# A change to a kernel

A Trainium2 kernel in Tile. Each change is traced through the code before it is run; then its result is given, and at the end why.

## The inputs

From the reference program:

~~~python
kernel_name = 'mk_recurrent_d1_jaxref_r4_cca3bb'
_drawn_inputs = setup_inputs
def setup_inputs(seed: int=0):
    np.random.seed(seed)
    _w = jnp.asarray
    def _L0_attn_setup():
        import jax, jax.numpy as jnp
        import numpy as np
        BATCH, SEQ, D_MODEL, N_HEADS, D_HEAD = (2, 512, 512, 16, 128)
        ATTN_SCALE = np.sqrt(D_HEAD).astype(np.float32)
        IGNORE = jnp.float32(-100000.0)
        key = jax.random.key(seed)
        ks = jax.random.split(key, 5)
        init = 1.0 / np.sqrt(D_MODEL)
        return {'x': jax.random.normal(ks[0], (BATCH, SEQ, D_MODEL), jnp.float32), 'W_Q': jax.random.normal(ks[1], (N_HEADS, D_MODEL, D_HEAD), jnp.float32) * init, 'W_K': jax.random.normal(ks[2], (N_HEADS, D_MODEL, D_HEAD), jnp.float32) * init, 'W_V': jax.random.normal(ks[3], (N_HEADS, D_MODEL, D_HEAD), jnp.float32) * init, 'W_O': jax.random.normal(ks[4], (N_HEADS, D_HEAD, D_MODEL), jnp.float32) * init, 'b_Q': jnp.zeros((N_HEADS, D_HEAD), jnp.float32), 'b_K': jnp.zeros((N_HEADS, D_HEAD), jnp.float32), 'b_V': jnp.zeros((N_HEADS, D_HEAD), jnp.float32), 'b_O': jnp.zeros((D_MODEL,), jnp.float32)}
    _L0_attn_in = _L0_attn_setup()
    def _L0_ffn_setup():
        import jax, jax.numpy as jnp
        import numpy as np
        HIDDEN = 512
        INTER = 1408
        B, S = (2, 512)
        def _ternary(key, shape):
            return jax.random.randint(key, shape, -1, 2).astype(jnp.float32)
        key = jax.random.key(seed)
        ks = jax.random.split(key, 7)
        x = jax.random.normal(ks[0], (B, S, HIDDEN), dtype=jnp.float32)
        gate_w = _ternary(ks[1], (INTER, HIDDEN))
        up_w = _ternary(ks[2], (INTER, HIDDEN))
        down_w = _ternary(ks[3], (HIDDEN, INTER))
        gate_s = jax.random.uniform(ks[4], (INTER,), minval=0.01, maxval=0.1, dtype=jnp.float32)
        up_s = jax.random.uniform(ks[5], (INTER,), minval=0.01, maxval=0.1, dtype=jnp.float32)
        down_s = jax.random.uniform(ks[6], (HIDDEN,), minval=0.01, maxval=0.1, dtype=jnp.float32)
        return {'x': x, 'gate_w': gate_w, 'up_w': up_w, 'down_w': down_w, 'gate_s': gate_s, 'up_s': up_s, 'down_s': down_s}
    _L0_ffn_in = _L0_ffn_setup()
    _d = {'L0_attn_x': _L0_attn_in['x'], 'L0_attn_W_Q': _L0_attn_in['W_Q'], 'L0_attn_W_K': _L0_attn_in['W_K'], 'L0_attn_W_V': _L0_attn_in['W_V'], 'L0_attn_W_O': _L0_attn_in['W_O'], 'L0_attn_b_Q': _L0_attn_in['b_Q'], 'L0_attn_b_K': _L0_attn_in['b_K'], 'L0_attn_b_V': _L0_attn_in['b_V'], 'L0_attn_b_O': _L0_attn_in['b_O'], 'L0_ffn_gate_w': _L0_ffn_in['gate_w'], 'L0_ffn_up_w': _L0_ffn_in['up_w'], 'L0_ffn_down_w': _L0_ffn_in['down_w'], 'L0_ffn_gate_s': _L0_ffn_in['gate_s'], 'L0_ffn_up_s': _L0_ffn_in['up_s'], 'L0_ffn_down_s': _L0_ffn_in['down_s']}
    _x0 = _d['L0_attn_x']
    _d['L0_attn_x'] = jax.random.normal(jax.random.fold_in(jax.random.key(seed), 1), (4, 512, 512), dtype=_x0.dtype)
    del _x0
    return _d
def setup_inputs(seed=0):
    import zlib
    import numpy as np
    out = dict(_drawn_inputs(seed))
    spreads = {'L0_attn_b_Q': (0.0, 0.315),
     'L0_attn_b_K': (0.0, 0.8),
     'L0_attn_b_V': (0.0, 0.1),
     'L0_attn_b_O': (0.0, 0.1)}
    factors = {}
    for name, (base, spread) in spreads.items():
        noise = np.random.default_rng([zlib.crc32(name.encode()), seed]).standard_normal(out[name].shape)
        drawn = base * np.exp(spread * noise) if base else spread * noise
        out[name] = jnp.asarray(drawn.astype(out[name].dtype))
    for name, factor in factors.items():
        out[name] = (out[name] * factor).astype(out[name].dtype)
    return out
~~~

## The kernel

This version passes the check below. Parts that the changes do not touch are left out, as marked.

~~~python
import math
from contextlib import ExitStack
import concourse.bass as bass
import concourse.tile as tile
from concourse import mybir
from concourse.bass import ts
from concourse.masks import make_causal_mask, make_identity
from concourse._compat import with_exitstack
F32 = mybir.dt.float32
F32R = mybir.dt.float32r
I32 = mybir.dt.int32
AF = mybir.ActivationFunctionType
ALU = mybir.AluOpType
AX = mybir.AxisListType
PSUM = bass.MemoryType.PSUM
P = 128
HG = 2
IGNORE = -100000.0
EPS = 1e-5
BIG = 3.0e38
WARM = 20
LINGER = 8
LOW_BITS = (1 << 12) - 1
class Split:
    def __init__(self, hi, lo):
        self.hi, self.lo = hi, lo
    def __getitem__(self, at):
        return Split(self.hi[at], self.lo[at])
    @property
    def hi32(self):
        return self.hi.bitcast(F32)
# ... lines 32 to 47 left out
):
    nc = tc.nc
    B, S, D = x.shape
    H, E = w_o.shape[0], w_o.shape[1]
    NF = gate_w.shape[0]
    ND = D // P
    NT = S // P
    NG = H // HG
    SCALE = 1.0 / math.sqrt(E)
    const = ctx.enter_context(tc.tile_pool(name="const", bufs=1))
    keep = ctx.enter_context(tc.tile_pool(name="keep", bufs=1))
    dram = ctx.enter_context(tc.tile_pool(name="dram", bufs=1, space=bass.MemoryType.DRAM))
    xnT = [
        Split(
            keep.tile([P, ND, S], F32R, name=f"xh{b}", tag=f"xh{b}"),
            keep.tile([P, ND, S], F32R, name=f"xl{b}", tag=f"xl{b}"),
# ... lines 64 to 66 left out
    acc_d = [
        [dram.tile([P, D], F32, name=f"acc{b}_{t}", tag=f"acc{b}_{t}") for t in range(NT)]
        for b in range(B)
    ]
    sum_d = [dram.tile([P, 2 * D], F32, name=f"sum{f}", tag=f"sum{f}") for f in range(NF)]
    def mm3(ps, a, b, first, last):
        nc.tensor.matmul(ps, a.hi, b.lo, start=first, stop=False)
        nc.tensor.matmul(ps, a.hi, b.hi, start=False, stop=False)
        nc.tensor.matmul(ps, a.lo, b.hi, start=False, stop=last)
    def mm3_all(ps, pairs):
        todo = [
            (getattr(a, i), getattr(b, k))
            for i, k in (("hi", "hi"), ("lo", "hi"), ("hi", "lo"))
            for a, b in pairs
        ]
        for n, (l, r) in enumerate(todo):
            nc.tensor.matmul(ps, l, r, start=n == 0, stop=n == len(todo) - 1)
            if side:
                side.pop(0)()
    side = []
    with ExitStack() as at:
        here = at.enter_context(tc.tile_pool(name="here", bufs=1))
        lnp = at.enter_context(tc.tile_pool(name="lnp", bufs=NT))
        small = at.enter_context(tc.tile_pool(name="small", bufs=8))
        rawp = at.enter_context(tc.tile_pool(name="rawp", bufs=4))
        wqkp = at.enter_context(tc.tile_pool(name="wqkp", bufs=2))
        wvop = at.enter_context(tc.tile_pool(name="wvop", bufs=1))
        qkp = at.enter_context(tc.tile_pool(name="qkp", bufs=1))
        vp = at.enter_context(tc.tile_pool(name="vp", bufs=2 * NT))
        pp = at.enter_context(tc.tile_pool(name="pp", bufs=1))
        zp = at.enter_context(tc.tile_pool(name="zp", bufs=HG + 1))
        ap = at.enter_context(tc.tile_pool(name="ap", bufs=4))
        ps_st = at.enter_context(tc.tile_pool(name="ps_st", bufs=3, space=PSUM))
        ps_mm = at.enter_context(tc.tile_pool(name="ps_mm", bufs=5, space=PSUM))
        x_in = {}
        def load_x(b, t):
            xt = lnp.tile([P, D], F32, name="xt", tag="xt")
            nc.sync.dma_start(out=xt, in_=x[b, ts(t, P), :])
            x_in[b, t] = xt
        here.tile([P, 40], F32, name="pad")
        ident = here.tile([P, P], F32, name="ident")
        mask = here.tile([P, S], F32, name="mask")
        eps = here.tile([P, 1], F32, name="eps")
        def load_const(pool, src, shape, name):
            t = pool.tile(shape, F32, name=name)
            nc.gpsimd.dma_start(out=t, in_=src)
            return t
        load_on = [nc.sync]
        def stage(src, name):
            r = rawp.tile([P, D], F32, name=name, tag="raw")
            load_on[0].dma_start(out=r, in_=src)
            return r
        def split_w(dst, raw):
            nc.scalar.copy(dst.hi, raw)
            return lambda on: on.tensor_tensor(dst.lo, raw, dst.hi32, ALU.subtract)
        def flat(s):
            return Split(s.hi.rearrange("p c e -> p (c e)"), s.lo.rearrange("p c e -> p (c e)"))
        def weight(pool, shape, name, tag):
            return Split(
                pool.tile(shape, F32R, name=name + "h", tag=tag + "h"),
                pool.tile(shape, F32R, name=name + "l", tag=tag + "l"),
            )
        wq, wk, wv, wo = {}, {}, {}, {}
        pending = []
        def split_pending(n, on=nc.gpsimd):
            lows = []
            for due, dst, raw in [p for p in pending if p[0] <= n]:
                lows.append(split_w(dst, raw))
                if on is not None:
                    lows[-1](on)
            pending[:] = [p for p in pending if p[0] > n]
            return lows
        def prepare(due, dst, src, name):
            pending.append((due, dst, stage(src, name)))
        def prepare_qk(h, due, due_k=None):
            for d, src, n, when in ((wq, w_q, "wq", due), (wk, w_k, "wk", due_k or due)):
                d[h] = weight(wqkp, [P, ND, E], f"{n}{h}", n)
                prepare(when, flat(d[h]), src[h].rearrange("p c e -> p (c e)"), f"{n}r{h}")
        def prepare_v(g, due):
            both = wvop.tile([P, 2, ND, HG * E], F32R, name=f"wv{g}", tag="wv")
            wv[g] = Split(both[:, 0], both[:, 1])
            wv[g].both = both
            half = ND // 2
            for i in range(2):
                c = slice(i * half, (i + 1) * half)
                src = w_v[g][:, c, :].rearrange("p c e -> p (c e)")
                prepare(due, flat(wv[g][:, c, :]), src, f"wvr{g}_{i}")
        def prepare_o(g, due):
            wo[g] = weight(wvop, [P, HG, D], f"wo{g}", "wo")
            for i in range(HG):
                prepare(due, wo[g][:, i, :], w_o[g * HG + i], f"wor{g}_{i}")
        xn_of, lo_of = {}, {}
        mv_of, ln_of = {}, {}
        def ln_stats(b, tt, only=None, mv=None):
            todo = list(enumerate(tt))
            if only is not None:
                todo = todo[only]
            if mv is None:
                mv = small.tile([P, len(tt), 2], F32, name="mv")
            for k, t in todo:
                st = small.tile([P, 6], F32, name="st")
                nc.vector.bn_stats(out=st, in_=x_in[b, t])
                nc.vector.bn_aggr(out=mv[:, k, :], in_=st)
            mv_of[b, tuple(tt)] = mv
            return mv
        def ln_sd(b, tt):
            mv = mv_of.pop((b, tuple(tt)))
            sd = small.tile([P, len(tt)], F32, name="sd")
            nc.scalar.activation(sd, mv[:, :, 1], AF.Sqrt, bias=eps)
            for k, t in enumerate(tt):
                ln_of[b, t] = mv[:, k, :], sd[:, k : k + 1]
        def table(func, to=None):
            if to is None:
                to = small.tile([P, 1], F32, name="junk")
            nc.scalar.activation(to, eps, func)
        def warm_up(n=WARM):
            junk = ps_st.tile([P, NT, P], F32, name="warm", tag="st")
            for k in range(n):
                nc.tensor.transpose(junk[:, k % NT, :], ident, ident)
        def ln_normalize(b, t):
            xt = x_in.pop((b, t))
            mv, sd = ln_of.pop((b, t))
            rstd = small.tile([P, 1], F32, name="rstd")
            nc.vector.reciprocal(rstd, sd)
            xn = lnp.tile([P, D], F32, name="xn")
            nc.vector.tensor_scalar(xn, xt, mv[:, 0:1], rstd, ALU.subtract, ALU.mult)
            xn_of[b, t] = xn
        def ln_transpose(b, t):
            for step in ln_transposes(b, t):
                step()
        def ln_transposes(b, t):
# ... lines 198 to 201 left out
            def step(c):
                if c == 0:
                    tr.append(pool.tile([P, ND, P], F32, name="tr", tag=tag))
                nc.tensor.transpose(tr[0][:, c, :], xn[:, ts(c, P)], ident)
                if c == ND - 1:
                    nc.scalar.copy(to.hi, tr[0])
                    lo_of[b, t] = lambda: nc.vector.tensor_tensor(
                        to.lo, tr[0], to.hi32, ALU.subtract
                    )
            return [lambda c=c: step(c) for c in range(ND)]
        def ln_low(b, t):
            lo_of.pop((b, t))()
        v_of, v_rest = {}, []
        def project_v(g, b, t):
            v = weight(vp, [P, HG * E], f"v{g}_{b}_{t}", "v")
            if g == 0:
                ps = ps_mm.tile([P, HG * E], F32, name="psv", tag="mm")
# ... lines 219 to 221 left out
            else:
                ps = ps_mm.tile([P, 2, HG * E], F32, name="psv", tag="mm")
# ... lines 224 to 232 left out
                if not v_rest:
                    v_rest.append(lnp.tile([P, D], F32, name="v_rest", tag="xn"))
# ... lines 235 to 239 left out
        def project(b, h, w, bias, name, parts=1):
            both = qkp.tile([P, 2, S], F32R, name=name, tag=name)
            q = Split(both[:, 0, :], both[:, 1, :])
            q.both = both
            for k in range(parts):
                at_ = ts(k, S // parts)
                ps = ps_mm.tile([P, S // parts], F32, name="ps" + name, tag="mm")
# ... lines 247 to 253 left out
        PACK = ((3,), (2,), (1, 0))
        Q = 32
        NQ = P // Q
        NS = NT * (NT + 1) // 2
        row = [t * (t + 1) // 2 * P for t in range(NT)]
        slot = [j * NT - j * (j - 1) // 2 for j in range(NT)]
        def softmax(qT, kT, between):
            p = pp.tile([P, NS * P], F32, name="p", tag="p")
            of = [p[:, row[t] : row[t] + (t + 1) * P] for t in range(NT)]
            nmax = {}
            for pack in PACK:
                sc = ps_st.tile([P, S], F32, name="sc", tag="st")
# ... lines 266 to 277 left out
                for t in pack:
                    n = (t + 1) * P
                    add = mask[:, S - n :]
                    if t == 0:
                        add = small.tile([P, P], F32, name="add", bufs=1)
                        nc.vector.tensor_tensor(add, two[:, P:], mask[:, S - P :], ALU.add)
                    nmax[t] = small.tile([P, 1], F32, name="nmax", bufs=8)
# ... lines 285 to 294 left out
            for pack in PACK:
                for t in pack:
                    tot = small.tile([P, 1], F32, name="tot", bufs=8)
                    rtot = small.tile([P, 1], F32, name="rtot", bufs=8)
# ... lines 299 to 306 left out
        def turn_p(of):
            sq = pp.tile([P, NQ, NS, Q], F32, name="sq", tag="sq")
# ... lines 309 to 320 left out
            by_query = dram.tile([NQ, Q, NQ, NS * Q], F32, name="turn", tag="turn", bufs=2)
# ... lines 322 to 325 left out
            raw = pp.tile([P, NQ, NS * Q], F32, name="ptr", tag="ptr", bufs=2)
# ... lines 327 to 331 left out
        def p_split():
            both = pp.tile([P, 2, NS, P], F32R, name="pt", tag="pt")
            pt = Split(both[:, 0], both[:, 1])
            pt.both = both
            return pt
# ... lines 337 to 341 left out
                def dst(part):
                    return part[:, :, k * Q : (k + half) * Q].rearrange(
                        "p s (b i) -> p b s i", i=Q
                    )
# ... lines 346 to 349 left out
        def transpose_p(of):
            pt = p_split()
            pairs = [(j, t) for j in range(NT) for t in range(j, NT)]
            for s0 in range(0, NS, NT):
                n = min(NT, NS - s0)
                tr = ps_st.tile([P, n, P], F32, name="trp", tag="st")
# ... lines 356 to 362 left out
        def attend(h, pt, vs, joined):
            z = ps_mm.tile([P, NT, P], F32, name="z", tag="mm")
# ... lines 365 to 375 left out
            if joined:
                z2 = ps_mm.tile([P, 2, P], F32, name="z2", tag="mm")
# ... lines 378 to 382 left out
            bias = bv_sb[:, h : h + 1]
            def leave(at_, src):
                nc.scalar.activation(zT.hi[:, at_], src, AF.Identity, bias=bias)
                nc.vector.scalar_tensor_tensor(
                    zT.lo[:, at_], src, bias, zT.hi32[:, at_], ALU.add, ALU.subtract
                )
# ... lines 389 to 392 left out
            rest = small.tile([P, 2, P], F32, name="rest", bufs=1)
# ... lines 394 to 399 left out
        def load_acc(g, b, t, a=None):
            if g > 0:
                if a is None:
                    a = ap.tile([P, D], F32, name="a", tag="a")
                nc.scalar.dma_start(out=a, in_=acc_d[b][t])
                acc_in[b, t] = a
        def project_out(g, b, t, zTs):
            ps = ps_mm.tile([P, D], F32, name="pso", tag="mm")
            for i in range(HG):
                mm3(ps, zTs[i][:, t, :], wo[g][:, i, :], i == 0, i == HG - 1)
            if g == 0:
                a = ap.tile([P, D], F32, name="a", tag="a")
                nc.vector.tensor_tensor(a, ps, bo_bc, ALU.add)
            else:
                a = acc_in.pop((b, t))
                nc.vector.tensor_tensor(a, ps, a, ALU.add)
            nc.sync.dma_start(out=acc_d[b][t], in_=a)
        def small_const():
            t = const.tile([P, 3 * H + 2 * NF], F32, name="consts")
            nc.scalar.dma_start(out=t, in_=consts)
            parts, at_ = [], 0
            for n in (H, H, H, NF, NF):
                parts.append(t[:, at_ : at_ + n])
                at_ += n
            return parts
        bits = here.tile([P, D], I32, name="bits")
        found = []
        def load_look(src, name):
            raw = lnp.tile([P, D], F32, name=name, tag="xt")
            nc.scalar.dma_start(out=raw, in_=src)
            return raw
        def look(*tiles):
            for t in tiles:
                nc.vector.tensor_tensor(bits, bits, t.bitcast(I32), ALU.bitwise_or)
        def chores():
            sums = [lnp.tile([P, D], F32, name=f"sums{k}", tag="xn") for k in range(2)]
# ... lines 436 to 463 left out
        def low_bits():
            nc.vector.tensor_single_scalar(bits, bits, LOW_BITS, ALU.bitwise_and)
            low = here.tile([P, 1], F32, name="low")
            nc.vector.tensor_reduce(low, bits, AX.X, ALU.max)
            return low
        def any_of(low):
            tot = ps_mm.tile([1, 1], F32, name="lows", tag="mm")
            nc.tensor.matmul(tot, low, ones, start=True, stop=True)
            got = const.tile([1, 1], I32, name="inexact")
            nc.vector.tensor_copy(got, tot)
            return got
        with tc.manual_schedule():
# ... lines 476 to 487 left out
            ones = here.tile([P, 1], F32, name="ones")
# ... lines 489 to 538 left out
            def attend_last(before, pt):
                g, b, i = before
                joined = B * HG < heads.index(before) < len(heads) - 3
                zs.setdefault((g, b), []).append(attend(g * HG + i, pt, v_of[g, b], joined))
            for n, (g, b, i) in enumerate(heads):
# ... lines 544 to 553 left out
                def fill(ks):
                    for t in ks:
                        if i == 0 and not (n == 0 and t < 2):
                            project_v(g, b, t)
                        if i == HG - 1 and prev is not None:
                            project_out(*prev, t, zs[prev])
# ... lines 560 to 577 left out
                if nxt is not None:
                    if ln_b is not None and n > 1:
                        ln_stats(ln_b, range(NT))
                    nh = nxt[0] * HG + nxt[2]
                    if n == 0:
                        ln_sd(ln_b, range(NT))
                        table(AF.Exp)
                        while len(norms) > NT // 2:
                            norms.pop(0)()
                    *_, qT = project(nxt[1], nh, wq[nh], bq_sb, "q")
# ... lines 588 to 594 left out
                if prev is not None:
                    cut = NT // 2 if n + HG < len(heads) else NT - 1
                    for t in range(cut) if i == 0 else range(cut, NT):
                        load_acc(*prev, t)
                if nxt is None:
                    a_last = wvop.tile([P, NT, D], F32, name="a_last", tag="wv")
# ... lines 601 to 616 left out
                if n == 1:
                    ln_stats(ln_b, range(NT))
                if ln_b is not None and n > 0:
                    ln_sd(ln_b, range(NT))
                    table(AF.Exp)
                if ln_next:
                    side.extend([lambda: None] * (2 * ND))
                    for t in range(NT):
                        side.extend(ln_transposes(b + 1, t))
                        side.append(lambda t=t: ln_low(b + 1, t))
                    fill(range(half, NT))
                    while side:
# ... lines 629 to 636 left out
                before = g, b, i
                if n == len(heads) - 4:
                    assert found
                    low = low_bits()
                if n == len(heads) - 3:
                    inexact = any_of(low)
            last = (NG - 1, B - 1)
            zs[last].append(attend(H - 1, pt, v_of[last], False))
            table(AF.Silu, const.tile([P, 1], F32, name="silu"))
            for t in range(NT):
                project_out(*last, t, zs[last])
            warm_up(LINGER)
    def silu_product(o, pd, c, a, xt):
        nc.vector.tensor_tensor(o[:, c], pd, ds_bc[:, c], ALU.mult)
        nc.scalar.activation(o[:, c], o[:, c], AF.Silu)
        nc.vector.tensor_tensor(o[:, c], o[:, c], a[:, c], ALU.mult)
        nc.vector.tensor_tensor(o[:, c], o[:, c], xt[:, c], ALU.add)
    def ffn_exact():
        with ExitStack() as ff:
            tp = ff.enter_context(tc.tile_pool(name="tp", bufs=1))
            fw = ff.enter_context(tc.tile_pool(name="fw", bufs=3))
            hp = ff.enter_context(tc.tile_pool(name="hp", bufs=NF + 1))
            fp = ff.enter_context(tc.tile_pool(name="fp", bufs=2))
            fa = ff.enter_context(tc.tile_pool(name="fa", bufs=3))
            wdp = ff.enter_context(tc.tile_pool(name="wdp", bufs=1))
            ps_x = ff.enter_context(tc.tile_pool(name="ps_x", bufs=3, space=PSUM))
            ps_y = ff.enter_context(tc.tile_pool(name="ps_y", bufs=1, space=PSUM))
            ps_z = ff.enter_context(tc.tile_pool(name="ps_z", bufs=2, space=PSUM))
            ps_d = ff.enter_context(tc.tile_pool(name="ps_d", bufs=2, space=PSUM))
            N2, D2 = S // 2, ND // 2
            PLAIN = (4, 1, 0, 0)
            blk = [
                [[xnT[b][:, k * D2 : (k + 1) * D2, ts(n, N2)] for n in range(2)] for k in range(2)]
                for b in range(B)
            ]
            first_t = Split(
                tp.tile([P, 3, D2, N2], F32R, name="th"), tp.tile([P, 3, D2, N2], F32R, name="tl")
            )
            t_of = {}
            def sums_of(b):
                (b11, b12), (b21, b22) = blk[b]
                if b < 2:
                    home = first_t
                else:
                    home = Split(
                        *(
                            part.rearrange("p c s -> p (c s)")[:, : 3 * D2 * N2].rearrange(
                                "p (k c s) -> p k c s", k=3, c=D2
                            )
                            for part in (xnT[b - 2].hi, xnT[b - 2].lo)
                        )
                    )
                t1, t2, t4 = (home[:, k] for k in range(3))
                t_of[b] = t1, t2, b12, t4
                p, q = (fp.tile([P, D2, N2], F32, name=n, tag=n, bufs=1) for n in ("tp", "tq"))
                dve = nc.vector.tensor_tensor
                def low(part):
                    return part.lo.bitcast(F32)
                steps = (
                    (p, b12.hi32, b11.hi32, ALU.subtract),
                    (q, low(b12), low(b11), ALU.subtract),
                    (p, p, q, ALU.add),
                    (t1, p),
                    (q, b22.hi32, p, ALU.subtract),
                    (q, q, low(b22), ALU.add),
                    (t1.lo, p, t1.hi32, ALU.subtract),
                    (t2, q),
                    (p, b21.hi32, q, ALU.subtract),
                    (p, p, low(b21), ALU.add),
                    (t2.lo, q, t2.hi32, ALU.subtract),
                    (t4, p),
                    (q, q, b11.hi32, ALU.subtract),
                    (q, q, low(b11), ALU.subtract),
                    (t4.lo, p, t4.hi32, ALU.subtract),
                    (b12, q),
                    (b12.lo, q, b12.hi32, ALU.subtract),
                )
                for o, *of in steps:
                    if len(of) == 1:
                        nc.scalar.copy(o.hi, *of)
                    else:
                        dve(o, *of)
                        yield
            wd, hid = {}, {}
            def load_down(k):
                wd[k] = wdp.tile([P, D], F32R, name=f"wd{k}", tag=f"wd{k}")
                nc.gpsimd.dma_start(out=wd[k], in_=down_w[k])
            def load(src, shape, tag, bufs=None):
                t = fw.tile(shape, F32R, name=tag, tag=tag, **({"bufs": bufs} if bufs else {}))
                nc.gpsimd.dma_start(out=t, in_=src)
                return t
            def product(ps, w, x_, more=False):
                todo = [
                    (w[:, c, :], part[:, c, :])
                    for part in (x_.hi, x_.lo)
                    for c in range(w.shape[1])
                ]
                for k, (l, r) in enumerate(todo):
                    nc.tensor.matmul(
                        ps, l, r, start=not more and k == 0, stop=k == len(todo) - 1,
                        skip_group_check=more,
                    )
            def leave_hid(b, hd):
                s = Split(
                    hp.tile([P, S], F32R, name="hh", tag="hh"),
                    hp.tile([P, S], F32R, name="hl", tag="hl"),
                )
                hid.setdefault(b, []).append(s)
                nc.scalar.copy(s.hi, hd)
                yield
                nc.vector.tensor_tensor(s.lo, hd, s.hi32, ALU.subtract)
            def times(o, up, f, sg):
                nc.vector.scalar_tensor_tensor(
                    o, up, us_sb[:, f : f + 1], sg, ALU.mult, ALU.mult
                )
            def silu(g, f):
                nc.scalar.activation(g, g, AF.Silu, scale=gs_sb[:, f : f + 1])
            def plain(b, f):
                g = load(gate_w[f], [P, ND, P], "wg")
                u1 = load(up_w[f][:, :D2], [P, D2, P], "ws4", 5)
                u2 = load(up_w[f][:, D2:], [P, D2, P], "wu2", 5)
                pg = ps_x.tile([P, S], F32, name="pg", tag="x")
                pu = ps_z.tile([P, S], F32, name="pu", tag="z")
                x_ = xnT[b]
                gated = []
                def gate():
                    product(pg, g, x_)
                    for k in range(2):
                        sg = fp.tile([P, N2], F32, name=f"sg{k}", tag=f"sg{k}")
                        nc.scalar.activation(
                            sg, pg[:, ts(k, N2)], AF.Silu, scale=gs_sb[:, f : f + 1]
                        )
                        gated.append(sg)
                hd = fp.tile([P, S], F32, name="hd")
                def up():
                    product(pu, u1, x_[:, :D2, :])
                    product(pu, u2, x_[:, D2:, :], True)
                def product_of():
                    for k in range(2):
                        times(hd[:, ts(k, N2)], pu[:, ts(k, N2)], f, gated[k])
                    gated.append(leave_hid(b, hd))
                def high():
                    next(gated[-1])
                def low():
                    next(gated[-1], None)
                return [(1, gate), (5, up), (7, product_of), (8.2, high), (9.5, low)]
            def seven(b, f):
                (b11, _), (b21, b22) = blk[b]
                t1, t2, t3, t4 = t_of[b]
                g = load(gate_w[f], [P, ND, P], "wg")
                u2_ = load(up_w[f][:, D2:], [P, D2, P], "wu2", 5)
                s_ = load(sum_d[f][:, : 3 * D2 * P].rearrange("p (c i) -> p c i", i=P),
                          [P, 3 * D2, P], "ws")
                s4 = load(sum_d[f][:, 3 * D2 * P :].rearrange("p (c i) -> p c i", i=P),
                          [P, D2, P], "ws4", 5)
                s1, s2, s3 = (s_[:, k * D2 : (k + 1) * D2] for k in range(3))
                px = ps_x.tile([P, N2], F32, name="px", tag="x")
                pz = ps_z.tile([P, N2], F32, name="pz", tag="z")
                made = {}
                def temp(name):
                    made[name] = fp.tile(
                        [P, N2], F32, name=name, tag=name, bufs=1 if name in ("s1", "u3") else 2
                    )
                    return made[name]
                def plus(o, ps, t):
                    nc.vector.tensor_tensor(temp(o), ps, made[t], ALU.add)
                def at0():
                    product(px, g[:, :D2], b11)
                    nc.scalar.copy(temp("s1"), px)
                def at1():
                    py = ps_y.tile([P, N2], F32, name="py", tag="y")
                    product(py, g[:, D2:], b21)
                    plus("sg0", py, "s1")
                def at3():
                    product(px, s2, t2, True)
                    nc.scalar.copy(temp("u2"), px)
                    silu(made["sg0"], f)
                def at5():
                    product(pz, s1, t1)
                def at6():
                    product(px, s3, t3, True)
                    nc.scalar.copy(temp("u3"), px)
                def at8():
                    plus("c22", pz, "u3")
                def at9():
                    product(px, u2_, t4, True)
                    made["hd"] = fp.tile([P, S], F32, name="hd")
                def at10():
                    times(made["hd"][:, :N2], px, f, made["sg0"])
                def at11():
                    product(pz, s4, b22, True)
                    plus("sg1", pz, "u2")
                def at13():
                    silu(made["sg1"], f)
                def at14():
                    times(made["hd"][:, N2:], made["c22"], f, made["sg1"])
                    made["left"] = leave_hid(b, made["hd"])
                def at16():
                    next(made["left"])
                def at17():
                    next(made["left"], None)
                places = {
                    0: at0, 1: at1, 3: at3, 5: at5, 6: at6, 8: at8, 9: at9, 10: at10, 11: at11,
                    14.2: at13, 16.2: at14, 18.5: at16, 20: at17,
                }
                moved = {}
                if f == PLAIN[b] > 0:
                    moved = {5: 2, 9: 10.5, 10: 11.6}
                elif f == PLAIN[b] + 1 > 1:
                    moved = {0: -3, 5: -2.5}
                return [(moved.get(n, n), what) for n, what in places.items()]
            tail_in = {}
            def load_tail(b, t, on=nc.sync):
                a = fa.tile([P, D], F32, name="fa")
                on.dma_start(out=a, in_=acc_d[b][t])
                xt = fa.tile([P, D], F32, name="fx")
                on.dma_start(out=xt, in_=x[b, ts(t, P), :])
                tail_in[b, t] = a, xt
            class Down:
                def __init__(self, b, t, c=slice(0, D), store=nc.sync, o=None):
                    self.b, self.t, self.c, self.store = b, t, c, store
                    self.o = fp.tile([P, D], F32, name="o") if o is None else o
                    self.ps = ps_d.tile([P, c.stop - c.start], F32, name="pd", tag="pd")
                def add(self, ff_):
                    for f in ff_:
                        h_ = hid[self.b][f][:, ts(self.t, P)]
                        for part in (h_.hi, h_.lo):
                            nc.tensor.matmul(
                                self.ps, part, wd[f][:, self.c],
                                start=f == 0 and part is h_.hi,
                                stop=f == NF - 1 and part is h_.lo,
                            )
                    return self
                def leave(self, last=True):
                    a, xt = tail_in[self.b, self.t]
                    silu_product(self.o, self.ps, self.c, a, xt)
                    self.store.dma_start(
                        out=out[self.b, ts(self.t, P), self.c], in_=self.o[:, self.c]
                    )
            with tc.manual_schedule():
                events, sums = [], sums_of(0)
                def run(upto):
                    events.sort(key=lambda e: e[0])
                    while events and events[0][0] < upto:
                        events.pop(0)[1]()
                def at_once(which):
                    for e in sorted(filter(which, events), key=lambda e: e[0]):
                        events.remove(e)
                        e[1]()
                def advance(n=99):
                    for _ in range(n):
                        next(sums, None)
                units = [(b, f) for b in range(B) for f in range(NF)]
                for k, (b, f) in enumerate(units):
                    at_ = 7 * k
                    if b > 0 and f == 1:
                        run(at_)
                        at_once(lambda e: e[2] == k - 2)
                        at_once(lambda e: e[2] == k - 1 and e[1].__name__ == "at8")
                        if b == 1:
                            sums = sums_of(b)
                            advance(5)
                        for t in range(NT - 1):
                            Down(b - 1, t).add(range(NF)).leave()
                            if b == 1:
                                advance(4)
                            if t + 3 < NT:
                                load_tail(b - 1, t + 3)
                    if f < PLAIN[b]:
                        unit = plain(b, f)
                        if b == 0:
                            advance((6, 3, 2, 1)[f])
                    else:
                        unit = seven(b, f)
                        if b == 0 and f == PLAIN[b]:
                            unit.append((2.2, advance))
                    late = k - (NF - 2) if k < NF + 1 else f - (NF - 4)
                    if 0 <= late < 3 and (b > 1 or k < NF + 1 or b == 1 and f > 1):
                        load_tail(0 if k < NF + 1 else b, late, nc.gpsimd)
                    if b == 0 and f > 1:
                        for n in range((f - 2) * NF // (NF - 2), (f - 1) * NF // (NF - 2)):
                            load_down(n)
                    if 0 < b < B - 1 and f == 2:
                        sums = sums_of(b + 1)
                    if 0 < b < B - 1 and 2 <= f < 9:
                        unit = sorted(
                            unit + [(2.5, lambda: advance(1)), (5.5, lambda: advance(1))],
                            key=lambda e: e[0],
                        )
                    events += [(at_ + n, what, k) for n, what in unit]
                    if b > 0 and f == 1:
                        at_once(lambda e: e[2] == k and e[1].__name__ in ("at0", "at1"))
                        Down(b - 1, NT - 1).add(range(NF)).leave()
                    run(at_ + 7)
                last = B - 1
                n0 = 7 * len(units)
                d0 = Down(last, 0).add(range(0, 4))
                run(n0 + 3)
                d0.add(range(4, 7))
                run(n0 + 6.5)
                d0.add(range(7, NF - 1))
                run(n0 + 99)
                d1 = Down(last, 1).add(range(NF // 2))
                d0.add([NF - 1]).leave()
                load_tail(last, 3)
                d1.add(range(NF // 2, NF)).leave()
                Down(last, 2).add(range(NF)).leave()
# ... lines 944 to 947 left out
    def ffn(exact):
        with ExitStack() as ff:
            fraw = None if exact else ff.enter_context(tc.tile_pool(name="fraw", bufs=2))
            fw = ff.enter_context(tc.tile_pool(name="fw", bufs=6 if exact else 2))
            wdp = ff.enter_context(tc.tile_pool(name="wdp", bufs=1))
            hp = ff.enter_context(tc.tile_pool(name="hp", bufs=NF + 1))
            fp = ff.enter_context(tc.tile_pool(name="fp", bufs=2))
            fa = ff.enter_context(tc.tile_pool(name="fa", bufs=NT if exact else 2))
            ps_g = ff.enter_context(tc.tile_pool(name="ps_g", bufs=2, space=PSUM))
            ps_d = ff.enter_context(tc.tile_pool(name="ps_d", bufs=2, space=PSUM))
            def fsplit(pool, shape, name, tag):
                return Split(
                    pool.tile(shape, F32R, name=name + "h", tag=tag + "h"),
                    pool.tile(shape, F32R, name=name + "l", tag=tag + "l"),
                )
            def fweight(pool, src, name, tag):
                hi = pool.tile([P, D], F32R, name=name + "h", tag=tag + "h")
                if exact:
                    nc.gpsimd.dma_start(out=hi, in_=src)
                    return Split(hi, None)
                lo = pool.tile([P, D], F32R, name=name + "l", tag=tag + "l")
                raw = fraw.tile([P, D], F32, name="r" + name, tag="fraw")
                nc.sync.dma_start(out=raw, in_=src)
                nc.scalar.copy(hi, raw)
                nc.vector.tensor_tensor(lo, raw, hi.bitcast(F32), ALU.subtract)
                return Split(hi, lo)
            def mm(ps, acts, w, weights_stay, first, last):
                pairs = [(acts.lo, w.hi), (acts.hi, w.hi)]
                if not exact:
                    pairs.append((acts.hi, w.lo))
                for k, (a, b) in enumerate(pairs):
                    l, r = (b, a) if weights_stay else (a, b)
                    nc.tensor.matmul(
                        ps, l, r, start=first and k == 0, stop=last and k == len(pairs) - 1
                    )
            wd, hid = {}, {}
            def gate_up(b, f):
                ps = {}
                ws = {}
                for n, src in (("g", gate_w), ("u", up_w)):
                    ws[n] = fweight(fw, src[f].rearrange("p c i -> p (c i)"), f"w{n}{f}", "w" + n)
                if b == 0 and f >= NF // 2:
                    for k in range(2 * (f - NF // 2), min(NF, 2 * (f - NF // 2 + 1))):
                        wd[k] = fweight(wdp, down_w[k], f"wd{k}", f"wd{k}")
                for n in "gu":
                    ps[n] = ps_g.tile([P, S], F32, name="p" + n, tag="p" + n)
                    w = Split(ws[n].hi.rearrange("p (c i) -> p c i", i=P),
                              None if exact else ws[n].lo.rearrange("p (c i) -> p c i", i=P))
                    for c in range(ND):
                        mm(ps[n], xnT[b][:, c, :],
                           Split(w.hi[:, c, :], None if exact else w.lo[:, c, :]),
                           True, c == 0, c == ND - 1)
                sg = fp.tile([P, S], F32, name="sg")
                nc.scalar.activation(sg, ps["g"], AF.Silu, scale=gs_sb[:, f : f + 1])
                hd = fp.tile([P, S], F32, name="hd")
                nc.vector.scalar_tensor_tensor(
                    hd, ps["u"], us_sb[:, f : f + 1], sg, ALU.mult, ALU.mult
                )
                s = fsplit(hp, [P, S], f"h{f}", "h")
                nc.scalar.copy(s.hi, hd)
                nc.vector.tensor_tensor(s.lo, hd, s.hi32, ALU.subtract)
                hid.setdefault(b, []).append(s)
            tail_in = {}
            def load_tail(b, tt):
                for t in tt:
                    a = fa.tile([P, D], F32, name="fa")
                    nc.sync.dma_start(out=a, in_=acc_d[b][t])
                    xt = fa.tile([P, D], F32, name="fx")
                    nc.sync.dma_start(out=xt, in_=x[b, ts(t, P), :])
                    tail_in[b, t] = a, xt
            def down(b, t, parts=1, store=nc.sync):
                if not exact:
                    load_tail(b, [t])
                a, xt = tail_in.pop((b, t))
                o = fp.tile([P, D], F32, name="o")
                for k in range(parts):
                    c = ts(k, D // parts)
                    pd = ps_d.tile([P, D // parts], F32, name="pd")
                    for f in range(NF):
                        w = Split(wd[f].hi[:, c], None if exact else wd[f].lo[:, c])
                        mm(pd, hid[b][f][:, ts(t, P)], w, False, f == 0, f == NF - 1)
                    nc.vector.tensor_tensor(o[:, c], pd, ds_bc[:, c], ALU.mult)
                    nc.scalar.activation(o[:, c], o[:, c], AF.Silu)
                    nc.vector.tensor_tensor(o[:, c], o[:, c], a[:, c], ALU.mult)
                    nc.vector.tensor_tensor(o[:, c], o[:, c], xt[:, c], ALU.add)
                    (store if k == parts - 1 else nc.sync).dma_start(out=out[b, ts(t, P), c], in_=o[:, c])
            with tc.manual_schedule():
                for b in range(B):
# ... lines 1036 to 1049 left out
def kernel(**inputs):
# ... lines 1051 to 1055 left out
    H, D, E = a["L0_attn_W_Q"].shape
    F = a["L0_ffn_gate_w"].shape[0]
    ND, NF = D // P, F // P
    def by_head(w):
        return w.reshape(H, ND, P, E).transpose(0, 2, 1, 3)
    def by_chunk(w):
        return w.reshape(NF, P, ND, P).transpose(0, 3, 2, 1)
# ... lines 1063 to 1089 left out
    for name, v in laid.items():
        v = np.ascontiguousarray(v)
        arrays[f"in_{name}"] = v
        args.append(
            nc.dram_tensor(f"in_{name}", v.shape, mybir.dt.from_np(v.dtype), kind="ExternalInput").ap()
        )
    args.append(nc.dram_tensor("out_0", x.shape, F32, kind="ExternalOutput").ap())
# ... lines 1097 to 1101 left out
~~~

## The check

Each version is built for the chip and then run in the instruction-level simulator with its race detector on. The run must end, and the outputs must be finite and agree with the reference within bounds. A version can fail by a data race, a semaphore race, a deadlock, NaN or inf, wrong values, a read of memory that it has not written, or a refusal by the build. The simulator fills memory that was never written with NaN and refuses most reads of bytes that still belong to an earlier tile. Tile gives a tile its slot at its first write; tiles of one tag take their slots in the order in which the code first writes them, while other ready work may be reordered; a deadlock over slots is found when the kernel is built. The race detector takes semaphore waits and drains, with what follows from them, as order. Queue order serves between TensorE's matmuls and transposes, except in the row-tile case below; on another engine it does not order a compute instruction's write after an earlier compute instruction's read, whatever the distance. It also counts as data races, when nothing orders them, two engines on one PSUM bank and 32-partition quadrant, reads included; two matmuls from different row tiles of one tiling mode into one bank and quadrant; and two Pool instructions in which different Q7 cores both read or both write the same 16 partitions, the cores being counted from each operand's start partition. A wait on an engine's compute instruction covers its earlier compute instructions. Most reads of SBUF or PSUM bytes last written under another tensor's name are refused, padding included.

## Change 1, to the kernel above

~~~diff
--- before.py
+++ after.py
@@ -672,12 +672,9 @@
             first_t = Split(
                 tp.tile([P, 3, D2, N2], F32R, name="th"), tp.tile([P, 3, D2, N2], F32R, name="tl")
             )
-            t_of = {}
-            def sums_of(b):
-                (b11, b12), (b21, b22) = blk[b]
-                if b < 2:
-                    home = first_t
-                else:
+            def t_blocks(b):
+                home = first_t
+                if b > 1:
                     home = Split(
                         *(
                             part.rearrange("p c s -> p (c s)")[:, : 3 * D2 * N2].rearrange(
@@ -686,8 +683,10 @@
                             for part in (xnT[b - 2].hi, xnT[b - 2].lo)
                         )
                     )
-                t1, t2, t4 = (home[:, k] for k in range(3))
-                t_of[b] = t1, t2, b12, t4
+                return *(home[:, k] for k in range(3)), blk[b][0][1]
+            def sums_of(b):
+                (b11, _), (b21, b22) = blk[b]
+                t1, t2, t4, b12 = t_blocks(b)
                 p, q = (fp.tile([P, D2, N2], F32, name=n, tag=n, bufs=1) for n in ("tp", "tq"))
                 dve = nc.vector.tensor_tensor
                 def low(part):
@@ -755,11 +754,11 @@
                 g = load(gate_w[f], [P, ND, P], "wg")
                 u1 = load(up_w[f][:, :D2], [P, D2, P], "ws4", 5)
                 u2 = load(up_w[f][:, D2:], [P, D2, P], "wu2", 5)
-                pg = ps_x.tile([P, S], F32, name="pg", tag="x")
-                pu = ps_z.tile([P, S], F32, name="pu", tag="z")
                 x_ = xnT[b]
                 gated = []
+                ps = []
                 def gate():
+                    pg = ps_x.tile([P, S], F32, name="pg", tag="x")
                     product(pg, g, x_)
                     for k in range(2):
                         sg = fp.tile([P, N2], F32, name=f"sg{k}", tag=f"sg{k}")
@@ -769,11 +768,13 @@
                         gated.append(sg)
                 hd = fp.tile([P, S], F32, name="hd")
                 def up():
+                    pu = ps_z.tile([P, S], F32, name="pu", tag="z")
+                    ps.append(pu)
                     product(pu, u1, x_[:, :D2, :])
                     product(pu, u2, x_[:, D2:, :], True)
                 def product_of():
                     for k in range(2):
-                        times(hd[:, ts(k, N2)], pu[:, ts(k, N2)], f, gated[k])
+                        times(hd[:, ts(k, N2)], ps[0][:, ts(k, N2)], f, gated[k])
                     gated.append(leave_hid(b, hd))
                 def high():
                     next(gated[-1])
@@ -782,7 +783,7 @@
                 return [(1, gate), (5, up), (7, product_of), (8.2, high), (9.5, low)]
             def seven(b, f):
                 (b11, _), (b21, b22) = blk[b]
-                t1, t2, t3, t4 = t_of[b]
+                t1, t2, t4, t3 = t_blocks(b)
                 g = load(gate_w[f], [P, ND, P], "wg")
                 u2_ = load(up_w[f][:, D2:], [P, D2, P], "wu2", 5)
                 s_ = load(sum_d[f][:, : 3 * D2 * P].rearrange("p (c i) -> p c i", i=P),
@@ -790,8 +791,6 @@
                 s4 = load(sum_d[f][:, 3 * D2 * P :].rearrange("p (c i) -> p c i", i=P),
                           [P, D2, P], "ws4", 5)
                 s1, s2, s3 = (s_[:, k * D2 : (k + 1) * D2] for k in range(3))
-                px = ps_x.tile([P, N2], F32, name="px", tag="x")
-                pz = ps_z.tile([P, N2], F32, name="pz", tag="z")
                 made = {}
                 def temp(name):
                     made[name] = fp.tile(
@@ -801,31 +800,33 @@
                 def plus(o, ps, t):
                     nc.vector.tensor_tensor(temp(o), ps, made[t], ALU.add)
                 def at0():
-                    product(px, g[:, :D2], b11)
-                    nc.scalar.copy(temp("s1"), px)
+                    made["x"] = ps_x.tile([P, N2], F32, name="px", tag="x")
+                    product(made["x"], g[:, :D2], b11)
+                    nc.scalar.copy(temp("s1"), made["x"])
                 def at1():
                     py = ps_y.tile([P, N2], F32, name="py", tag="y")
                     product(py, g[:, D2:], b21)
                     plus("sg0", py, "s1")
                 def at3():
-                    product(px, s2, t2, True)
-                    nc.scalar.copy(temp("u2"), px)
+                    product(made["x"], s2, t2, True)
+                    nc.scalar.copy(temp("u2"), made["x"])
                     silu(made["sg0"], f)
                 def at5():
-                    product(pz, s1, t1)
+                    made["z"] = ps_z.tile([P, N2], F32, name="pz", tag="z")
+                    product(made["z"], s1, t1)
                 def at6():
-                    product(px, s3, t3, True)
-                    nc.scalar.copy(temp("u3"), px)
+                    product(made["x"], s3, t3, True)
+                    nc.scalar.copy(temp("u3"), made["x"])
                 def at8():
-                    plus("c22", pz, "u3")
+                    plus("c22", made["z"], "u3")
                 def at9():
-                    product(px, u2_, t4, True)
+                    product(made["x"], u2_, t4, True)
                     made["hd"] = fp.tile([P, S], F32, name="hd")
                 def at10():
-                    times(made["hd"][:, :N2], px, f, made["sg0"])
+                    times(made["hd"][:, :N2], made["x"], f, made["sg0"])
                 def at11():
-                    product(pz, s4, b22, True)
-                    plus("sg1", pz, "u2")
+                    product(made["z"], s4, b22, True)
+                    plus("sg1", made["z"], "u2")
                 def at13():
                     silu(made["sg1"], f)
                 def at14():
@@ -837,7 +838,7 @@
                     next(made["left"], None)
                 places = {
                     0: at0, 1: at1, 3: at3, 5: at5, 6: at6, 8: at8, 9: at9, 10: at10, 11: at11,
-                    14.2: at13, 16.2: at14, 18.5: at16, 20: at17,
+                    14.2: at13, 16.2: at14, 18.5: at16, 22.2: at17,
                 }
                 moved = {}
                 if f == PLAIN[b] > 0:
@@ -887,12 +888,38 @@
                     for _ in range(n):
                         next(sums, None)
                 units = [(b, f) for b in range(B) for f in range(NF)]
+                def add(k):
+                    if k >= len(units):
+                        return
+                    b, f = units[k]
+                    if f < PLAIN[b]:
+                        unit = plain(b, f)
+                    else:
+                        unit = seven(b, f)
+                    if b == 0 and f == PLAIN[b]:
+                        unit.append((2.2, advance))
+                    if 0 < b < B - 1 and 2 <= f < 9:
+                        unit += [(2.5, lambda: advance(1)), (5.5, lambda: advance(1))]
+                    events.extend((7 * k + n, what, k) for n, what in sorted(unit, key=lambda e: e[0]))
+                    if NF - 1 <= k < NF + 2:
+                        load_tail(0, k - (NF - 1), nc.gpsimd)
+                    elif k > NF + 2 and 0 <= f - (NF - 4) < 3:
+                        load_tail(b, f - (NF - 4), nc.gpsimd)
+                    if b == 0 and f > 1:
+                        for n in range((f - 2) * NF // (NF - 2), (f - 1) * NF // (NF - 2)):
+                            load_down(n)
+                add(0)
                 for k, (b, f) in enumerate(units):
                     at_ = 7 * k
+                    add(k + 1)
+                    if b == 0 and f < PLAIN[b]:
+                        advance((6, 3, 2, 1)[f])
+                    if 0 < b < B - 1 and f == 2:
+                        sums = sums_of(b + 1)
                     if b > 0 and f == 1:
                         run(at_)
-                        at_once(lambda e: e[2] == k - 2)
-                        at_once(lambda e: e[2] == k - 1 and e[1].__name__ == "at8")
+                        at_once(lambda e: e[2] <= k - 2)
+                        at_once(lambda e: e[2] == k - 1 and (b == 1 or e[1].__name__ == "at8"))
                         if b == 1:
                             sums = sums_of(b)
                             advance(5)
@@ -902,29 +929,6 @@
                                 advance(4)
                             if t + 3 < NT:
                                 load_tail(b - 1, t + 3)
-                    if f < PLAIN[b]:
-                        unit = plain(b, f)
-                        if b == 0:
-                            advance((6, 3, 2, 1)[f])
-                    else:
-                        unit = seven(b, f)
-                        if b == 0 and f == PLAIN[b]:
-                            unit.append((2.2, advance))
-                    late = k - (NF - 2) if k < NF + 1 else f - (NF - 4)
-                    if 0 <= late < 3 and (b > 1 or k < NF + 1 or b == 1 and f > 1):
-                        load_tail(0 if k < NF + 1 else b, late, nc.gpsimd)
-                    if b == 0 and f > 1:
-                        for n in range((f - 2) * NF // (NF - 2), (f - 1) * NF // (NF - 2)):
-                            load_down(n)
-                    if 0 < b < B - 1 and f == 2:
-                        sums = sums_of(b + 1)
-                    if 0 < b < B - 1 and 2 <= f < 9:
-                        unit = sorted(
-                            unit + [(2.5, lambda: advance(1)), (5.5, lambda: advance(1))],
-                            key=lambda e: e[0],
-                        )
-                    events += [(at_ + n, what, k) for n, what in unit]
-                    if b > 0 and f == 1:
                         at_once(lambda e: e[2] == k and e[1].__name__ in ("at0", "at1"))
                         Down(b - 1, NT - 1).add(range(NF)).leave()
                     run(at_ + 7)
@@ -933,7 +937,7 @@
                 d0 = Down(last, 0).add(range(0, 4))
                 run(n0 + 3)
                 d0.add(range(4, 7))
-                run(n0 + 6.5)
+                run(n0 + 9)
                 d0.add(range(7, NF - 1))
                 run(n0 + 99)
                 d1 = Down(last, 1).add(range(NF // 2))
~~~

### Trace

1. Hunks in order.
- `t_of` gives way to `t_blocks(b)`, returning views of `first_t` or `xnT[b-2]` plus block b12.
- `plain`: the `tile()` calls of `pg` (tag x) and `pu` (tag z) move into `gate` and `up`.
- `seven`: unpacks `t_blocks(b)`; `px` and `pz` become `made["x"]` and `made["z"]`, created in `at0` and `at5`.
- `at17` moves from 20 to 22.2 (tags hd, hl).
- `add(k)` builds each unit one trip early: loads of wg, ws, wu2, ws4, wd, fa, fx.
- The flush at `f == 1` widens to `<= k - 2` and, for b = 1, to all of unit k-1.
- The tail's `run(n0 + 6.5)` becomes `run(n0 + 9)`.

2. Numbers: B = 4, NF = 11, NT = 4, N2 = 256, D2 = 2, k = 11b + f, 44 units, n0 = 308. An event of unit k runs at 7k + n, and `run` is strict (`< upto`). `chores`, which writes `sum_d`, is partly left out and is not touched by the diff.

3. Do the views keep their roles? `t_blocks` returns home 0, 1, 2 and `blk[b][0][1]`. `sums_of` names them `t1, t2, t4, b12` and `seven` names them `t1, t2, t4, t3`. The old tuple was `t1, t2, b12, t4` read as `t1, t2, t3, t4`, so each name is bound to the same bytes.

4. Are the t blocks written before they are read? `sums_of` has 13 yields: `t1.lo` is the 6th, `t2.lo` the 9th, `t4.lo` the 12th, `b12.lo` the 13th.
- b = 0: trips 0 to 3 advance 6+3+2+1 = 12. Unit 4 reads t1 at 30. `advance` at 30.2 overwrites b12, after unit 3's `up` at 26 and before `at6` at 34.
- Unit 5's moved events now run at their true places, `at0` at 32 and `at5` at 32.5. They read b11 and t1, both written.
- b = 1: trip 12 advances 5 + 3×4 = 17, at least 13. Before that, `run(84)` cannot reach unit 12 (from 84) or unit 13 (88, 88.5).
- `first_t` is rewritten only after `run(84)` has emitted every batch-0 reader.
- b = 2: `sums = sums_of(b + 1)` is set on trip 13. Unit 13's first `advance(1)` is at 93.5, beyond trip 12's `run(91)`. Units f = 2 to 8 give 14 steps.
- `xnT[0]` has no reader after trip 12. `xnT[1]` has none after trip 23's flush, and `sums_of(3)` starts on trip 24.

5. Does the later `at17` starve tag hd (2 slots)? Unit k holds hd from 7k+10 to 7k+22.2, and unit k+2 first writes at 7k+24.
- Unit 4 holds 39.6 to 50.2, unit 5 holds 45 to 57.2, unit 6 writes at 52, unit 7 at 59.
- The tight spot is plain unit 11: `product_of` at 84, while unit 9 holds to 85.2 and unit 10 to 92.2.
- Trip 11's `run(84)` excludes 84. Trip 12 flushes units 9 and 10 first and only then runs unit 11's events, so both slots' readers precede the write.
- Unit 12 holds 95.6 to 106.2, unit 13 holds 101 to 113.2, unit 14 writes at 108. Never three at once.

6. PSUM slots with the early events.
- Tag z (2): unit 3 `pu` 26 to 28, unit 4 30 to 39, unit 5 32.5 to 46, unit 6 from 47. Unit 10 holds 75 to 81, unit 11 from 82 to the flush, unit 12 86 to 95, unit 13 88.5 to 102, unit 14 from 103.
- Tag x (3): unit 4 28 to 39.6, unit 5 32 to 45, unit 6 42 to 52. At most two are live.
- The pools still total 3+1+2+2 = 8 banks.
- The Trainium skill, "PSUM — Partial Sum Buffer", states that a first matmul clears the written-bits of its whole bank. Each tile is padded to its own bank, and `at0` and `at5` still carry `start` before the `more=True` products of the same tile, so no open group loses its bits.

7. SBUF temporaries.
- s1 (1 slot): unit 4 28 to 29, unit 5 32 to 36, unit 6 from 42. Unit 12's `at0` and `at1` run by `at_once`, ahead of unit 13 at 88.
- sg0: 29 to 39.6, 36 to 45, next at 43.
- u2: 31 to 39, 38 to 46, next at 45.
- c22: 36 to 44.2, 43 to 51.2, next at 50.
- sg1: unit 9 74 to 79.2, unit 11 from 78, unit 10 from 81.
Each new write follows the last read of the tile two back.

8. Early loads on GpSimd: can a load wait for a reader emitted later? The load for unit k+1 is emitted at 7k.
- wg (3): the slot of unit k-2 was last read at 7k-13.
- ws (3): last read at 7k-8.
- ws4 and wu2 (5): last read by 7k-17.
- Trip 12, `add(13)`: wg holds units 11, 12, 13, and unit 10's was read at 71. ws holds 10, 12, 13, and unit 9's was read at 69.
Every release is upstream of the load.

9. Tails and down weights.
- `NF - 1 <= k < NF + 2` gives k = 10, 11, 12, hence tails (0,0) to (0,2) on trips 9, 10, 11, filling 3 slots. Tail (0,3) loads after `Down(0, 0)` has left.
- `k > NF + 2` with f = 7, 8, 9 gives k = 18 to 20, 29 to 31, 40 to 42, each after the previous batch's four Downs.
- `load_down` over f = 2 to 10 covers n = 0 up to 9×11//9 = 11, so wd 0 to 10 are loaded before trip 12.

10. Does a `Down` read an unwritten `hl`?
- Trip 23: unit 20's `at17` is at 162.2, past `run(161)`, and `<= k - 2` picks it up with unit 21's. Trips 12 and 34 work alike.
- End: f = 6 is unit 39, 273 + 22.2 = 295.2. f = 9 is unit 42, 294 + 22.2 = 316.2, below `run(n0 + 9)` = 317. f = 10 follows `run(n0 + 99)`.

11. Tags hh and hl (12 slots): trip 12 holds 11 tiles of batch 0 plus unit 11's, exactly 12. Unit 12's `at16` at 102.5 comes after `Down(0, 3)`. Unit 22 writes at 172.5, after all Downs of batch 1 on trip 23.

12. No operand, shape, pool size or manual wait changed, and Tile derives the waits from the emitted order. No slot cycle, unwritten read or changed arithmetic was found. The riskiest new access is unit 11's write of hd at 84 against unit 9's delayed `at17`, closed by `at_once(lambda e: e[2] <= k - 2)`. Next comes the read of `hid[3][9].lo`, closed by `run(n0 + 9)`. The version is expected to pass.

Verdict before the run: it passes the check (chance of passing: 88 in 100).

### Result

The version passed the check. It also gave the right result on a Trainium2 chip.

## Why change 1 passed

A near version read memory that it had not written, or went out of bounds:

~~~text
RuntimeError: Attempt to read data for sbuf tensor hl_12519 (id: 2220) accessed memory that's potentially conflicting with
  - wo7l_10722 (line 127, id: 1894)
~~~

From that version to this one:

~~~diff
--- before.py
+++ after.py
@@ -919,5 +919,5 @@
                     if b > 0 and f == 1:
                         run(at_)
-                        at_once(lambda e: e[2] == k - 2)
+                        at_once(lambda e: e[2] <= k - 2)
                         at_once(lambda e: e[2] == k - 1 and (b == 1 or e[1].__name__ == "at8"))
                         if b == 1:
~~~

The change moves `at17`, the only writer of a `seven` unit's `hl` tile (`nc.vector.tensor_tensor(s.lo, hd, s.hi32, ALU.subtract)`), from place 20 to 22.2. At a batch boundary k = 11b + 1, the `Down(b - 1, t).add(range(NF))` calls read `hl` of all 11 units k-12 to k-2. Unit k-3's `at17` now stands at 7(k-3) + 22.2 = 7k + 1.2, beyond the strict `run(at_)`. At place 20 it stood at 7k - 1 and ran in time, so `== k - 2` sufficed in the old kernel.

`at_once(lambda e: e[2] <= k - 2)` emits the late write before the Downs. With `== k - 2` the matmul on `h_.lo` of f = 9 is emitted before the tile's first write, on trip 12 first (unit 9, 85.2 against 84). The message names an `hl` tile whose bytes were last written as `wo7l`, an attention weight. It does not name the unit; unit 9 is likely.

The rule comes from the code and the check: a write must be emitted before its first read, and most reads of bytes last written under another name are refused. The tail has the same exposure: unit 42's `at17` at 316.2 is covered by `run(n0 + 9)` = 317; the old 314.5 bound would miss it (not run).

The trace in hindsight. The decisive step was step 10: it placed unit 20's `at17` at 162.2, past `run(161)`, and closed it with `<= k - 2`; step 5 did the same for unit 9 at 85.2. Step 12 named the right closing line but ranked it under the hd slot of unit 11; the near version's message concerns the `hl` read by `Down`, which step 10 had covered at the batch boundaries. The pass bears out the conclusion of the slot counts in steps 5 to 8 and 11, not each count: the build found no cycle. Step 2 noted `chores` as partly left out, and no step leaned on it.

To carry over. When an event in a hand-ordered schedule is delayed, recompute its position against every `run` bound and every flush filter that precedes a reader of its tile. A delay that crosses a multiple of the unit stride pulls an older unit into the set that must be flushed.
